# A change to a kernel

A Trainium2 kernel in raw Bass. Each change is traced through the code before it is run; then its result is given, and at the end why.

## The inputs

From the reference program:

~~~python
kernel_name = 'mk_adj_resnorm_d1_adj_r2_4248be'
_drawn_inputs = setup_inputs
def setup_inputs(seed: int=0):
    np.random.seed(seed)
    _w = jnp.asarray
    def _rec_inputs():
        import jax
        import jax.numpy as jnp
        _gk = jax.random.key(seed)
        x = 7.22e-05 + 1 * jax.random.normal(jax.random.fold_in(_gk, 1), (32, 256, 256), jnp.float32)
        _a = jax.random.bernoulli(jax.random.fold_in(_gk, 2), 0.0078125, (32, 256, 256))
        _a = jnp.logical_or(_a, jnp.swapaxes(_a, -1, -2))
        _a = jnp.logical_or(_a, jnp.eye(256, dtype=bool))
        _af = _a.astype(jnp.float32)
        _af = _af * jax.random.uniform(jax.random.fold_in(_gk, 3), (32, 256, 256), jnp.float32, 0.05, 1)
        adj = _af
        return (x, adj)
    x, adj = _rec_inputs()
    def _L0_gnn_setup():
        import jax, jax.numpy as jnp
        import numpy as np
        EPS_LN = 1e-05
        def hypergraph_conv(x, adj, W, b):
            N, C, _ = adj.shape
            H = (adj != 0).astype(x.dtype)
            w = adj.reshape(N, -1)[:, :C]
            xw = jnp.einsum('ncd,hd->nch', x, W)
            Dn = jnp.einsum('nce,ne->nc', H, w)
            Dn = jnp.where(Dn > 0, 1.0 / Dn, 0.0)
            Be = H.sum(axis=1)
            Be = jnp.where(Be > 0, 1.0 / Be, 0.0)
            m = Be[:, :, None] * jnp.einsum('nce,nch->neh', H, xw)
            out = Dn[:, :, None] * jnp.einsum('nce,neh->nch', H, m)
            return out + b
        def layer_norm(x, g, b):
            mu = jnp.mean(x, axis=-1, keepdims=True)
            var = jnp.var(x, axis=-1, keepdims=True)
            return (x - mu) * jax.lax.rsqrt(var + EPS_LN) * g + b
        key = jax.random.key(seed)
        ks = jax.random.split(key, 4)
        N, C, Din, Dh, Dout = (16, 512, 256, 512, 256)
        x = jax.random.normal(ks[0], (N, C, Din), dtype=jnp.float32)
        adj = jax.random.uniform(ks[1], (N, C, C), dtype=jnp.float32, minval=0.1, maxval=1.0)
        W1 = jax.random.normal(ks[2], (Dh, Din), dtype=jnp.float32) * (1.0 / np.sqrt(Din))
        b1 = jnp.zeros((Dh,), dtype=jnp.float32)
        gamma = jnp.ones((Dh,), dtype=jnp.float32)
        beta = jnp.zeros((Dh,), dtype=jnp.float32)
        W2 = jax.random.normal(ks[3], (Dout, Dh), dtype=jnp.float32) * (1.0 / np.sqrt(Dh))
        b2 = jnp.zeros((Dout,), dtype=jnp.float32)
        return {'x': x, 'adj': adj, 'W1': W1, 'b1': b1, 'gamma': gamma, 'beta': beta, 'W2': W2, 'b2': b2}
    _L0_gnn_all = _L0_gnn_setup()
    _L0_gnn_in = {k: v for k, v in _L0_gnn_all.items() if k in ('W1', 'b1', 'gamma', 'beta', 'W2', 'b2')}
    del _L0_gnn_all
    return {'x': x, 'adj': adj, 'L0_gnn_W1': _L0_gnn_in['W1'], 'L0_gnn_b1': _L0_gnn_in['b1'], 'L0_gnn_gamma': _L0_gnn_in['gamma'], 'L0_gnn_beta': _L0_gnn_in['beta'], 'L0_gnn_W2': _L0_gnn_in['W2'], 'L0_gnn_b2': _L0_gnn_in['b2']}
def setup_inputs(seed=0):
    import zlib
    import numpy as np
    out = dict(_drawn_inputs(seed))
    spreads = {'L0_gnn_b1': (0.0, 0.1),
     'L0_gnn_gamma': (1.0, 0.2),
     'L0_gnn_beta': (0.0, 0.1),
     'L0_gnn_b2': (0.0, 0.1)}
    factors = {}
    for name, (base, spread) in spreads.items():
        noise = np.random.default_rng([zlib.crc32(name.encode()), seed]).standard_normal(out[name].shape)
        drawn = base * np.exp(spread * noise) if base else spread * noise
        out[name] = jnp.asarray(drawn.astype(out[name].dtype))
    for name, factor in factors.items():
        out[name] = (out[name] * factor).astype(out[name].dtype)
    return out
~~~

## The kernel

This version passes the check below. Parts that the changes do not touch are left out, as marked.

~~~python
from contextlib import ExitStack
import concourse.bass as bass
from concourse import mybir
ALU = mybir.AluOpType
ACT = mybir.ActivationFunctionType
F32 = mybir.dt.float32
F32R = mybir.dt.float32r
BF16 = mybir.dt.bfloat16
AX_X = mybir.AxisListType.X
P = 128
EPS = 1e-5
TINY = 1.1754944e-38
SUMS = 32
def hypergraph_resnorm_kernel(nc, x, adj, W1, b1, gamma, beta, W2, b2, out):
    N, C, DI = x.shape
    DH = W1.shape[0]
    DO = W2.shape[0]
    CT, ET, DT, HT_, OT = C // P, C // P, DI // P, DH // P, DO // P
    assert C == 2 * P and DI == DO == 2 * P and DH == 4 * P and N % 2 == 0 and N >= 12
    x_rows = x.rearrange("n (p t) d -> n p t d", t=CT)
    adj_rows = adj.rearrange("n (p t) e -> n p t e", t=CT)
    out_rows = out.rearrange("n (p t) d -> n p t d", t=CT)
    with ExitStack() as ctx:
        def sb(name, shape, dt=F32):
            return ctx.enter_context(nc.sbuf_tensor(name, shape, dt))
        def bank(name, shape):
            return ctx.enter_context(nc.psum_tensor(name, shape, F32))
        def sem(name):
            return ctx.enter_context(nc.semaphore(name))
# ... lines 30 to 33 left out
        w1_in = sb("w1_in", [P, HT_, DI])
        w2_in = sb("w2_in", [P, OT, DH])
        gamma_all = sb("gamma_all", [P, DH])
        beta_all = sb("beta_all", [P, DH])
        wrow_in = sb("wrow_in", [N, C])
        b1_all = sb("b1_all", [P, DH])
        b2_all = sb("b2_all", [P, DO])
        edge_w = sb("edge_w", [P, ET, N, 2], F32R)
        w1_hi = sb("w1_hi", [P, DT, DH], F32R)
        w1_lo = sb("w1_lo", [P, DT, DH], F32R)
        w2_g = sb("w2_g", [P, OT, DH])
        w2_part = sb("w2_part", [P, OT, DH // SUMS])
        w2_mean = sb("w2_mean", [P, OT])
        w2_shift = sb("w2_shift", [P, OT])
        w2_c = sb("w2_c", [P, OT, DH])
        w2_b = sb("w2_b", [P, OT, DH])
        beta_part = sb("beta_part", [P, OT, DH // SUMS])
        beta_col = sb("beta_col", [P, OT])
        beta_rep = sb("beta_rep", [P, OT, P])
        w2_hi = sb("w2_hi", [P, HT_, DO], F32R)
        w2_lo = sb("w2_lo", [P, HT_, DO], F32R)
        beta_w2 = sb("beta_w2", [P, DO])
        x_in = [sb(f"x_in{j}", [P, CT, DI]) for j in range(2)]
        adj_in = [sb(f"adj_in{j}", [P, CT, C]) for j in range(2)]
        res = [sb(f"res{j}", [P, CT, DO]) for j in range(2)]
        t_sb = [sb(f"t_sb{j}", [P, CT, DO]) for j in range(2)]
        out_sb = [sb(f"out_sb{j}", [P, CT, DO]) for j in range(2)]
        a_hi = [sb(f"a_hi{j}", [P, CT, C], F32R) for j in range(2)]
        a_lo = [sb(f"a_lo{j}", [P, CT, C], F32R) for j in range(2)]
        node_inv = [sb(f"node_inv{j}", [P, CT]) for j in range(2)]
        h = sb("h", [P, CT, C], BF16)
# ... lines 65 to 71 left out
        hb_lo = sb("hb_lo", [P, ET, C], F32R)
        node_w = sb("node_w", [P, CT])
        node_w1 = sb("node_w1", [P, CT])
        node_r = sb("node_r", [P, CT])
        x_hi = sb("x_hi", [P, CT, DI], F32R)
        x_lo = sb("x_lo", [P, CT, DI], F32R)
# ... lines 78 to 98 left out
        aps = bank("aps", [P, CT, 512])
        qs = bank("qs", [P, 512])
        ts = ctx.enter_context(nc.psum_tensor("ts", [P, 1024], BF16))
# ... lines 102 to 105 left out
        d_ps = aps[:, :, C:C + 2]
        p_ps = aps[:, 0, :].rearrange("p (k c) -> p k c", k=DT)
# ... lines 108 to 136 left out
        s_w2b = sem("s_w2_beta")
        s_bsum = sem("s_beta_sums")
        s_brep = sem("s_beta_rep")
        s_bT = sem("s_beta_w2_spread")
# ... lines 141 to 146 left out
        T_done = sem("T_done")
        A_tile = sem("A_tile")
        P_done = sem("P_done")
        Z_tile = sem("Z_tile")
# ... lines 151 to 153 left out
        ht_tile = sem("ht_tile")
        edge_n1_done = sem("edge_n1_done")
        edge_inv_done = sem("edge_inv_done")
        edge_hi_done = sem("edge_hi_done")
        edge_lo_done = sem("edge_lo_done")
        hb_hi_done = sem("hb_hi_done")
        hb_lo_done = sem("hb_lo_done")
        a_hi_tile = sem("a_hi_tile")
        a_lo_tile = sem("a_lo_tile")
        node_w_done = sem("node_w_done")
        node_w1_done = sem("node_w1_done")
        node_r_done = sem("node_r_done")
        node_inv_done = sem("node_inv_done")
        x_hi_done = sem("x_hi_done")
        x_lo_done = sem("x_lo_done")
        res_b_done = sem("res_b_done")
        res_done = sem("res_done")
        p_hi_done = sem("p_hi_done")
        p_lo_done = sem("p_lo_done")
# ... lines 173 to 190 left out
        def known(m, j):
            return not isinstance(m, int) or 0 <= 2 * m + j < N
        def ones_(m, j):
            return 2 * m + (j + 1)
        def tiles(m, j, t):
            return 4 * m + (2 * j + t + 1)
        def loads(m, j):
            return 16 * m + 16 * (j // 2 + 1)
        def wait(eng, s, value):
            if not isinstance(value, int) or value > 0:
                eng.wait_ge(s, value)
        def run(eng, slot, setup=None, ahead=2):
            slot(-1, 0)
            if setup:
                setup()
            slot(-1, 1)
            for m in range(2):
                slot(m, 0)
                slot(m, 1)
            whole = (N - ahead) // 2
            with eng.Fori(2, whole) as m:
                slot(m, 0)
                slot(m, 1)
            for m in range(whole, N // 2):
                slot(m, 0)
                slot(m, 1)
            slot(N // 2, 0)
            slot(N // 2, 1)
        block = ctx.enter_context(nc.Block())
        @block.sync
        def _(sp):
            def load_x(m, j):
                if known(m, j):
                    sp.dma_start(x_in[j % 2][:, :, :], x_rows[2 * m + j]).then_inc(x_loaded[j % 2], 16)
            def load_adj(m, j):
                if known(m, j):
                    sp.dma_start(adj_in[j % 2][:, :, :], adj_rows[2 * m + j]).then_inc(adj_loaded[j % 2], 16)
            def rows(a):
                return a.rearrange("(a d) -> a d", a=1).broadcast_to([P, a.shape[0]])
# ... lines 230 to 240 left out
            def slot(m, j):
                if known(m, j + 4) and known(m, j + 2):
                    wait(sp, h_done, ones_(m, j + 2))
                    load_adj(m, j + 4)
                if known(m, j + 3) and known(m, j + 1):
                    wait(sp, x_hi_done, ones_(m, j + 1))
                    wait(sp, x_lo_done, ones_(m, j + 1))
                    wait(sp, res_done, ones_(m, j + 1))
                    load_x(m, j + 3)
                if known(m, j - 2):
                    wait(sp, out_tile, tiles(m, j - 2, 1))
                    sp.dma_start(out_rows[2 * m + (j - 2)], out_sb[j % 2][:, :, :]) \
                      .then_inc(out_stored[j % 2], 16)
# ... lines 254 to 257 left out
        def _(pe):
            def transpose_h(m, j):
                wait(pe, h_done, ones_(m, j))
                wait(pe, ht_tile, tiles(m, j - 1, 1))
                for t in range(CT):
                    for k in range(ET):
                        ins = pe.transpose(t_ps[:, k, t * P:(t + 1) * P], h[:, t, k * P:(k + 1) * P],
                                           ident_b[:, :])
                ins.then_inc(T_done, 1)
            def build_a(m, j):
                wait(pe, hb_hi_done, ones_(m, j))
                wait(pe, hb_lo_done, ones_(m, j))
                wait(pe, edge_w_done, ones_(m, j))
                wait(pe, p_lo_done, ones_(m, j - 1))
                wait(pe, node_w_done, ones_(m, j - 1))
                for t in range(CT):
                    at = slice(t * P, (t + 1) * P)
                    for k in range(ET):
                        pe.matmul(aps[:, t, 0:C + 2], ht[:, k, at], hb_hi[:, k, :], start=(k == 0),
                                  stop=False)
                        ins = pe.matmul(a_ps[:, t, :], ht[:, k, at], hb_lo[:, k, :], start=False,
                                        stop=(k == ET - 1))
                    ins.then_inc(A_tile, 1)
            def products(out_, terms):
                for n, (lhs, rhs) in enumerate(terms):
                    ins = pe.matmul(out_, lhs, rhs, start=(n == 0), stop=(n == len(terms) - 1))
                return ins
            def aggregate_x(m, j):
                wait(pe, x_hi_done, ones_(m, j))
                wait(pe, a_hi_tile, tiles(m, j, 1))
                wait(pe, x_lo_done, ones_(m, j))
                wait(pe, a_lo_tile, tiles(m, j, 1))
                wait(pe, node_w_done, ones_(m, j))
                n = j % 2
                for k in range(DT):
                    terms = [(x_hi[:, t, k * P:(k + 1) * P], a[n][:, t, :])
                             for t in range(CT) for a in (a_hi, a_lo)]
                    terms += [(x_lo[:, t, k * P:(k + 1) * P], a_hi[n][:, t, :]) for t in range(CT)]
                    ins = products(p_ps[:, k, :], terms)
                ins.then_inc(P_done, 1)
            def hidden(m, j):
                wait(pe, p_hi_done, ones_(m, j))
                wait(pe, r_lo_tile, tiles(m, j - 1, 1))
                for t in range(CT):
                    at = slice(t * P, (t + 1) * P)
                    for k in range(DT):
                        for w in (w1_hi, w1_lo):
                            pe.matmul(z_ps[t][:, :], p_hi[:, k, at], w[:, k, :],
                                      start=(k == 0 and w is w1_hi), stop=False)
                    if t == 0:
                        wait(pe, p_lo_done, ones_(m, j))
                    for k in range(DT):
                        ins = pe.matmul(z_ps[t][:, :], p_lo[:, k, at], w1_hi[:, k, :], start=False,
                                        stop=(k == DT - 1))
                    ins.then_inc(Z_tile, 1)
            def transpose_r(m, j):
                wait(pe, v_tile, tiles(m, j, 1))
                for t in range(CT):
                    wait(pe, r_tile, tiles(m, j, t))
                    for k in range(HT_):
                        ins = pe.transpose(r_ps[k // 2][:, k % 2, t * P:(t + 1) * P],
                                           r[:, t, k * P:(k + 1) * P], ident[:, :])
                        if t == CT - 1 and k % 2:
                            ins.then_inc(R_half, 1)
            def project(m, j, t):
                wait(pe, y_tile, tiles(m, j - 1, t))
# ... lines 324 to 330 left out
                for k in range(HT_):
                    if t == 0 and k % 2 == 0:
                        wait(pe, r_lo_tile, tiles(m, j, k // 2))
                    ins = pe.matmul(y_ps[t], r_lo[:, k, at], w2_hi[:, k, :], start=False,
                                    stop=(k == HT_ - 1))
                ins.then_inc(Y_tile, 1)
            def aggregate_y(m, j):
                wait(pe, t_tile, tiles(m, j - 1, 1))
                wait(pe, y_hi_tile, tiles(m, j, 1))
                n = j % 2
                for t in range(CT):
                    at = slice(t * P, (t + 1) * P)
                    for k in range(CT):
                        for a in (a_hi, a_lo):
                            pe.matmul(q_ps[:, t, :], a[n][:, k, at], y_hi[:, k, :],
                                      start=(k == 0 and a is a_hi), stop=False)
                    if t == 0:
                        wait(pe, y_lo_tile, tiles(m, j, 1))
                    for k in range(CT):
                        ins = pe.matmul(q_ps[:, t, :], a_hi[n][:, k, at], y_lo[:, k, :], start=False,
                                        stop=(k == CT - 1))
                ins.then_inc(Q_done, 1)
            def setup():
                pe.wait_ge(s_wrow, 16)
                for k in range(ET):
                    ins = pe.transpose(wcol_ps[:, k, :], wrow_in[:, k * P:(k + 1) * P], ident[0:N, 0:N])
                ins.then_inc(s_ewT, 1)
                pe.wait_ge(s_w1, 16)
                for d in range(DT):
                    for k in range(HT_):
                        ins = pe.transpose(w1_ps[d][:, k * P:(k + 1) * P], w1_in[:, k, d * P:(d + 1) * P],
                                           ident[:, :])
                    ins.then_inc(s_w1T, 1)
                pe.wait_ge(s_ewl, 1)
            def setup_w2():
                pe.wait_ge(s_w2c, OT)
                for k in range(HT_):
                    for o in range(OT):
                        ins = pe.transpose(w2_ps[k // 2][:, k % 2, o * P:(o + 1) * P],
                                           w2_c[:, o, k * P:(k + 1) * P], ident[:, :])
                    if k % 2:
                        ins.then_inc(s_w2T, 1)
            def setup_beta():
                pe.wait_ge(s_brep, OT)
                for o in range(OT):
                    ins = pe.transpose(beta_ps[:, o * P:(o + 1) * P], beta_rep[:, o, :], ident[:, :])
                ins.then_inc(s_bT, 1)
            def slot(m, j):
                if known(m, j):
                    if isinstance(m, int) and 2 * m + j == 0:
                        pe.wait_ge(s_w1h, DT)
                        pe.wait_ge(s_w1l, DT)
                    hidden(m, j)
                if isinstance(m, int) and 2 * m + j == 0:
                    setup_w2()
                if known(m, j + 1):
                    build_a(m, j + 1)
                if known(m, j - 1):
                    if isinstance(m, int) and 2 * m + j == 1:
                        pe.wait_ge(s_bw2, 1)
                    aggregate_y(m, j - 1)
                if known(m, j):
                    transpose_r(m, j)
                if known(m, j + 2):
                    transpose_h(m, j + 2)
                if known(m, j + 1):
                    aggregate_x(m, j + 1)
                if isinstance(m, int) and 2 * m + j == 0:
                    pe.wait_ge(s_w2h, 2)
                    pe.wait_ge(s_w2l, 2)
                if known(m, j):
                    project(m, j, 0)
                if isinstance(m, int) and 2 * m + j == 0:
                    setup_beta()
                if known(m, j):
                    project(m, j, 1)
            pe.wait_ge(s_const, 3)
            run(pe, slot, setup)
        @block.vector
        def _(dve):
            def setup():
                dve.wait_ge(s_ewT, 1)
                dve.tensor_copy(edge_w[:, :, :, 0], wcol_ps).then_inc(s_ewh, 1)
                dve.wait_ge(s_ewh, 1)
                dve.tensor_tensor(edge_w[:, :, :, 1], wcol_ps, edge_w[:, :, :, 0].bitcast(F32),
                                  ALU.subtract).then_inc(s_ewl, 1)
                for d in range(DT):
                    dve.wait_ge(s_w1h, d + 1)
                    dve.tensor_tensor(w1_lo[:, d, :], w1_ps[d][:, :], w1_hi[:, d, :].bitcast(F32),
                                      ALU.subtract).then_inc(s_w1l, 1)
            def setup_w2_rows():
                dve.wait_ge(s_w2, 16)
                dve.wait_ge(s_gamma, 16)
                for o in range(OT):
                    dve.tensor_tensor(w2_g[:, o, :], w2_in[:, o, :], gamma_all[:, :],
                                      ALU.mult).then_inc(s_w2g, 1)
                dve.wait_ge(s_w2g, OT)
                dve.tensor_reduce(w2_part[:, :, :], w2_g[:, :, :].rearrange("p o (a b) -> p o a b", b=SUMS),
                                  AX_X, ALU.add).then_inc(s_w2s, 1)
                dve.wait_ge(s_w2s, 1)
                dve.tensor_reduce(w2_mean[:, :], w2_part[:, :, :], AX_X, ALU.add).then_inc(s_w2s, 1)
                dve.wait_ge(s_w2s, 2)
                dve.tensor_scalar(w2_shift[:, :], w2_mean[:, :], -1.0 / DH, None, ALU.mult).then_inc(s_w2s, 1)
                dve.wait_ge(s_w2s, 3)
                for o in range(OT):
                    dve.tensor_scalar(w2_c[:, o, :], w2_g[:, o, :], w2_shift[:, o:o + 1], None,
                                      ALU.add).then_inc(s_w2c, 1)
            def setup_beta():
                dve.wait_ge(s_w2b, OT)
                dve.tensor_reduce(beta_part[:, :, :], w2_b[:, :, :].rearrange("p o (a b) -> p o a b", b=SUMS),
                                  AX_X, ALU.add).then_inc(s_bsum, 1)
                dve.wait_ge(s_bsum, 1)
                dve.tensor_reduce(beta_col[:, :], beta_part[:, :, :], AX_X, ALU.add).then_inc(s_bsum, 1)
            def setup_w2():
                for k in range(2):
                    dve.wait_ge(s_w2h, k + 1)
                    dve.tensor_tensor(w2_lo[:, 2 * k:2 * k + 2, :], w2_ps[k],
                                      w2_hi[:, 2 * k:2 * k + 2, :].bitcast(F32),
                                      ALU.subtract).then_inc(s_w2l, 1)
            def setup_beta_row():
                dve.wait_ge(s_bT, 1)
                dve.tensor_copy(beta_w2[:, :], beta_ps).then_inc(s_bw2, 1)
            def conv1_out(m, j, t):
                if t == 0:
                    wait(dve, node_inv_done, ones_(m, j))
                    wait(dve, R_half, tiles(m, j - 1, 1))
                    if isinstance(m, int) and 2 * m + j == 0:
                        dve.wait_ge(s_b1, 16)
                wait(dve, r_tile, tiles(m, j - 1, t))
                wait(dve, Z_tile, tiles(m, j, t))
                dve.scalar_tensor_tensor(v[:, t, :], z_ps[t][:, :], node_inv[j % 2][:, t:t + 1],
                                         b1_all[:, :], ALU.mult, ALU.add).then_inc(v_tile, 1)
            def stats1(m, j, t):
                wait(dve, r_tile, tiles(m, j, t))
                wait(dve, mv_done, ones_(m, j - 1))
                dve.bn_stats(st[:, t, :], r[:, t, :]).then_inc(st1_tile, 1)
            def stats2(m, j, t):
                wait(dve, t_tile, tiles(m, j, t))
                wait(dve, mv_done, ones_(m, j + 1))
                dve.bn_stats(st[:, CT + t, :], t_sb[j % 2][:, t, :]).then_inc(st2_tile, 1)
            def columns(m, j):
                return (0 if known(m, j) else CT), (2 * CT if known(m, j - 2) else CT)
            def before_means(m, j):
                if known(m, j):
                    wait(dve, st1_tile, tiles(m, j, 1))
                if known(m, j - 2):
                    wait(dve, st2_tile, tiles(m, j - 2, 1))
                wait(dve, sd_done, ones_(m, j - 1))
                wait(dve, newton_a_done, ones_(m, j - 1))
                wait(dve, shift_done, ones_(m, j - 3))
            def means(m, j):
                a, b = columns(m, j)
                for c in range(a, b):
                    ins = dve.bn_aggr(mv[:, c, :], st[:, c, :])
                ins.then_inc(mv_done, 1)
            def invert(m, j):
                a, b = columns(m, j)
                wait(dve, sd_done, ones_(m, j))
                wait(dve, rstd_done, ones_(m, j - 1))
                dve.reciprocal(sd_inv[:, a:b], sd[:, a:b]).then_inc(sd_inv_done, 1)
            def newton1(m, j):
                a, b = columns(m, j)
                wait(dve, sd_inv_done, ones_(m, j))
                wait(dve, newton_b_done, ones_(m, j - 1))
                dve.scalar_tensor_tensor(newton_a[:, a:b], mv[:, a:b, 1], EPS, sd_inv[:, a:b],
                                         ALU.add, ALU.mult).then_inc(newton_a_done, 1)
            def newton2(m, j):
                a, b = columns(m, j)
                wait(dve, newton_a_done, ones_(m, j))
                wait(dve, rstd_done, ones_(m, j - 1))
                dve.scalar_tensor_tensor(newton_b[:, a:b], newton_a[:, a:b], -0.5, sd_inv[:, a:b],
                                         ALU.mult, ALU.mult).then_inc(newton_b_done, 1)
            def newton3(m, j):
                a, b = columns(m, j)
                wait(dve, newton_b_done, ones_(m, j))
                if known(m, j - 1):
                    wait(dve, y_tile, tiles(m, j - 1, 1))
                wait(dve, out_tile, tiles(m, j - 3, 1))
                dve.scalar_tensor_tensor(rstd[:, a:b], newton_b[:, a:b], 1.5, sd_inv[:, a:b],
                                         ALU.add, ALU.mult).then_inc(rstd_done, 1)
            def shifts(m, j):
                wait(dve, rstd_done, ones_(m, j))
                wait(dve, out_tile, tiles(m, j - 3, 1))
                dve.scalar_tensor_tensor(shift[:, :], mv[:, CT:, 0], -1.0, rstd[:, CT:],
                                         ALU.mult, ALU.mult).then_inc(shift_done, 1)
            def conv2_out(m, j, t):
                if t == 0:
                    wait(dve, Q_done, ones_(m, j))
                    wait(dve, res_done, ones_(m, j))
                wait(dve, out_tile, tiles(m, j - 2, t))
                dve.scalar_tensor_tensor(t_sb[j % 2][:, t, :], q_ps[:, t, :], node_inv[j % 2][:, t:t + 1],
                                         res[j % 2][:, t, :], ALU.mult, ALU.add).then_inc(t_tile, 1)
            def split_r(m, j, k):
                wait(dve, r_hi_tile, tiles(m, j, k))
                wait(dve, Y_tile, tiles(m, j - 1, 1))
                dve.tensor_tensor(r_lo[:, 2 * k:2 * k + 2, :], r_ps[k],
                                  r_hi[:, 2 * k:2 * k + 2, :].bitcast(F32), ALU.subtract).then_inc(r_lo_tile, 1)
            def split_a(m, j, t):
                wait(dve, a_hi_tile, tiles(m, j, t))
                if t == 0:
                    wait(dve, Q_done, ones_(m, j - 2))
                dve.tensor_tensor(a_lo[j % 2][:, t, :], a_ps[:, t, :], a_hi[j % 2][:, t, :].bitcast(F32),
                                  ALU.subtract).then_inc(a_lo_tile, 1)
            def project_out(m, j, t):
                if t == 0:
                    wait(dve, rstd_done, ones_(m, j))
                if isinstance(m, int) and 2 * m + j == 0:
                    dve.wait_ge(s_bw2, 1)
                wait(dve, Y_tile, tiles(m, j, t))
                wait(dve, y_lo_tile, tiles(m, j - 1, t))
                wait(dve, y_hi_tile, tiles(m, j - 1, t))
                dve.scalar_tensor_tensor(y[:, t, :], y_ps[t], rstd[:, t:t + 1], beta_w2[:, :],
                                         ALU.mult, ALU.add).then_inc(y_tile, 1)
            def node_weight(m, j):
                wait(dve, A_tile, tiles(m, j, 1))
                wait(dve, node_inv_done, ones_(m, j - 1))
                dve.tensor_reduce(node_w[:, :], d_ps, AX_X, ALU.add).then_inc(node_w_done, 1)
            def node_guard(m, j):
                wait(dve, node_w_done, ones_(m, j))
                dve.tensor_scalar(node_w1[:, :], node_w[:, :], TINY, None, ALU.max).then_inc(node_w1_done, 1)
            def node_recip(m, j):
                wait(dve, node_w1_done, ones_(m, j))
                dve.reciprocal(node_r[:, :], node_w1[:, :]).then_inc(node_r_done, 1)
            def node_inverse(m, j):
                wait(dve, node_r_done, ones_(m, j))
                wait(dve, t_tile, tiles(m, j - 2, 1))
                dve.scalar_tensor_tensor(node_inv[j % 2][:, :], node_w[:, :], 0.0, node_r[:, :],
                                         ALU.is_gt, ALU.mult).then_inc(node_inv_done, 1)
            def incidence(m, j):
                wait(dve, adj_loaded[j % 2], loads(m, j))
                wait(dve, T_done, ones_(m, j - 1))
                dve.tensor_scalar(h[:, :, :], adj_in[j % 2][:, :, :], 0.0, None,
                                  ALU.not_equal).then_inc(h_done, 1)
            def edge_weight(m, j):
                if isinstance(m, int) and 2 * m + j == 0:
                    dve.wait_ge(s_ewl, 1)
                wait(dve, A_tile, tiles(m, j - 1, 1))
                if isinstance(m, int):
                    w = edge_w[:, :, 2 * m + j, :]
                else:
                    w = edge_w[:, :, bass.ds(2 * m + j, 1), :].rearrange("p k n h -> p k (n h)")
                dve.tensor_scalar(hb_hi[:, :, C:C + 2], w.bitcast(F32), 1.0, None, ALU.mult) \
                   .then_inc(edge_w_done, 1)
            def edge_guard(m, j):
                wait(dve, ht_tile, tiles(m, j, 1))
                dve.tensor_scalar(edge_n1[:, :], edge_n[:, :], 1.0, None, ALU.max).then_inc(edge_n1_done, 1)
            def edge_recip(m, j):
                wait(dve, edge_n1_done, ones_(m, j))
                dve.reciprocal(edge_inv[:, :], edge_n1[:, :]).then_inc(edge_inv_done, 1)
            def split_p(m, j):
                wait(dve, p_hi_done, ones_(m, j))
                wait(dve, Z_tile, tiles(m, j - 1, 1))
                dve.tensor_tensor(p_lo[:, :, :], p_ps, p_hi[:, :, :].bitcast(F32),
                                  ALU.subtract).then_inc(p_lo_done, 1)
            def slot(m, j):
                first = isinstance(m, int) and 2 * m + j == 0
                rows = known(m, j) or known(m, j - 2)
                if known(m, j - 1):
                    project_out(m, j - 1, 1)
                if known(m, j - 2):
                    stats2(m, j - 2, 1)
                if known(m, j + 1):
                    edge_weight(m, j + 1)
                if known(m, j + 2):
                    incidence(m, j + 2)
                if first:
                    setup_w2_rows()
                if known(m, j):
                    conv1_out(m, j, 0)
                    conv1_out(m, j, 1)
                    if first:
                        setup_beta()
                        setup_w2()
                    stats1(m, j, 0)
                if known(m, j + 1):
                    split_a(m, j + 1, 0)
                if known(m, j):
                    stats1(m, j, 1)
                if known(m, j + 1):
                    split_a(m, j + 1, 1)
                    node_weight(m, j + 1)
                if rows:
                    before_means(m, j)
                if known(m, j - 1):
                    conv2_out(m, j - 1, 0)
                elif rows:
                    dve.memset(spare[:, j:j + 1], 0.0)
                if rows:
                    means(m, j)
                if known(m, j - 1):
# ... lines 621 to 627 left out
                if rows:
                    newton1(m, j)
                if known(m, j + 1):
                    node_guard(m, j + 1)
                if known(m, j + 2):
                    edge_guard(m, j + 2)
                if rows:
                    newton2(m, j)
                if known(m, j + 1):
                    split_p(m, j + 1)
                if rows:
                    newton3(m, j)
                if known(m, j + 1):
                    node_recip(m, j + 1)
                if known(m, j + 2):
                    edge_recip(m, j + 2)
                if first:
                    setup_beta_row()
                if known(m, j):
                    project_out(m, j, 0)
                if known(m, j - 2):
                    shifts(m, j)
                if known(m, j + 1):
                    node_inverse(m, j + 1)
                if known(m, j - 1):
                    stats2(m, j - 1, 0)
            run(dve, slot, setup)
        @block.scalar
        def _(act):
            def setup():
                for d in range(DT):
                    act.wait_ge(s_w1T, d + 1)
                    act.copy(w1_hi[:, d, :], w1_ps[d][:, :]).then_inc(s_w1h, 1)
            def setup_w2():
                for k in range(2):
                    act.wait_ge(s_w2T, k + 1)
                    act.copy(w2_hi[:, 2 * k:2 * k + 2, :], w2_ps[k]).then_inc(s_w2h, 1)
            def incidence(m, j, k):
                if k == 0:
                    wait(act, T_done, ones_(m, j))
                    wait(act, A_tile, tiles(m, j - 1, 1))
                    wait(act, hb_lo_done, ones_(m, j - 1))
                    wait(act, hb_hi_done, ones_(m, j - 1))
                    wait(act, edge_n1_done, ones_(m, j - 1))
                act.activation(ht[:, k, :], t_ps[:, k, :], ACT.Copy,
                               accum_out=edge_n[:, k:k + 1]).then_inc(ht_tile, 1)
            def y_high(m, j, t):
                wait(act, y_tile, tiles(m, j, t))
                wait(act, Q_done, ones_(m, j - 1))
                act.copy(y_hi[:, t, :], y[:, t, :]).then_inc(y_hi_tile, 1)
            def relu(m, j, t):
                wait(act, v_tile, tiles(m, j, t))
                wait(act, R_half, tiles(m, j - 1, 1))
                wait(act, st1_tile, tiles(m, j - 1, t))
                act.activation(r[:, t, :], v[:, t, :], ACT.Relu).then_inc(r_tile, 1)
            def r_high(m, j, k):
                wait(act, R_half, tiles(m, j, k))
                wait(act, Y_tile, tiles(m, j - 1, 1))
                act.copy(r_hi[:, 2 * k:2 * k + 2, :], r_ps[k]).then_inc(r_hi_tile, 1)
            def deviations(m, j):
                a, b = (0 if known(m, j) else CT), (2 * CT if known(m, j - 2) else CT)
                wait(act, mv_done, ones_(m, j))
                wait(act, sd_inv_done, ones_(m, j - 1))
                act.activation(sd[:, a:b], mv[:, a:b, 1], ACT.Sqrt, bias=eps[:, 0:1]).then_inc(sd_done, 1)
            def a_high(m, j, t):
                wait(act, A_tile, tiles(m, j, t))
                if t == 0:
                    wait(act, Q_done, ones_(m, j - 2))
                act.copy(a_hi[j % 2][:, t, :], a_ps[:, t, :]).then_inc(a_hi_tile, 1)
            def p_high(m, j):
                wait(act, P_done, ones_(m, j))
                wait(act, Z_tile, tiles(m, j - 1, 1))
                act.copy(p_hi[:, :, :], p_ps).then_inc(p_hi_done, 1)
            def normalise(m, j, t):
                if t == 0:
                    wait(act, shift_done, ones_(m, j))
                    wait(act, out_stored[j % 2], loads(m, j - 2))
                act.activation(out_sb[j % 2][:, t, :], t_sb[j % 2][:, t, :], ACT.Identity,
                               bias=shift[:, t:t + 1], scale=rstd[:, CT + t:CT + t + 1]).then_inc(out_tile, 1)
            def x_high(m, j):
                wait(act, x_loaded[j % 2], loads(m, j))
                wait(act, P_done, ones_(m, j - 1))
                act.copy(x_hi[:, :, :], x_in[j % 2][:, :, :]).then_inc(x_hi_done, 1)
            def slot(m, j):
                if known(m, j - 1):
                    y_high(m, j - 1, 1)
                if known(m, j + 1):
                    x_high(m, j + 1)
                if known(m, j):
                    relu(m, j, 0)
                if known(m, j + 1):
                    a_high(m, j + 1, 0)
                if known(m, j):
                    relu(m, j, 1)
                if known(m, j + 1):
                    a_high(m, j + 1, 1)
                if isinstance(m, int) and 2 * m + j == 0:
                    setup_w2()
                if known(m, j):
                    r_high(m, j, 0)
                    r_high(m, j, 1)
                if known(m, j) or known(m, j - 2):
                    deviations(m, j)
                if known(m, j + 2):
                    incidence(m, j + 2, 0)
                    incidence(m, j + 2, 1)
                if known(m, j + 1):
                    p_high(m, j + 1)
                if known(m, j - 2):
                    normalise(m, j - 2, 0)
                    normalise(m, j - 2, 1)
                if known(m, j):
                    y_high(m, j, 0)
            act.wait_ge(s_const, 3)
            act.activation(sd[:, :], ones[:, 0:2 * CT], ACT.Sqrt, bias=eps[:, 0:1]).then_inc(s_root, 1)
            act.wait_ge(s_root, 1)
            run(act, slot, setup)
        @block.gpsimd
        def _(pool):
            def setup_beta():
                pool.wait_ge(s_w2, 16)
                pool.wait_ge(s_beta, 16)
                for o in range(OT):
                    pool.tensor_tensor(w2_b[:, o, :], w2_in[:, o, :], beta_all[:, :],
                                       ALU.mult).then_inc(s_w2b, 1)
            def setup_beta_rep():
                pool.wait_ge(s_bsum, 2)
                for o in range(OT):
                    pool.tensor_scalar(beta_rep[:, o, :], ones[:, :], beta_col[:, o:o + 1], 1.0,
                                       ALU.mult, ALU.mult).then_inc(s_brep, 1)
            def y_low(m, j, t):
                wait(pool, y_hi_tile, tiles(m, j, t))
                wait(pool, y_tile, tiles(m, j, t))
                wait(pool, Q_done, ones_(m, j - 1))
                pool.tensor_tensor(y_lo[:, t, :], y[:, t, :], y_hi[:, t, :].bitcast(F32),
                                   ALU.subtract).then_inc(y_lo_tile, 1)
            def hb_high(m, j):
                wait(pool, edge_inv_done, ones_(m, j))
                wait(pool, ht_tile, tiles(m, j, 1))
                wait(pool, A_tile, tiles(m, j - 1, 1))
                pool.tensor_tensor(hb_hi[:, :, 0:C], ht[:, :, :].bitcast(F32),
                                   edge_inv[:, :].unsqueeze(2).broadcast_to([P, ET, C]),
                                   ALU.mult).then_inc(hb_hi_done, 1)
            def edge_split(m, j):
                wait(pool, edge_inv_done, ones_(m, j))
                pool.tensor_tensor(edge_inv_hi[:, :], edge_inv[:, :], ones[:, 0:ET],
                                   ALU.mult).then_inc(edge_hi_done, 1)
                wait(pool, edge_hi_done, ones_(m, j))
                pool.tensor_tensor(edge_inv_lo[:, :], edge_inv[:, :], edge_inv_hi[:, :].bitcast(F32),
                                   ALU.subtract).then_inc(edge_lo_done, 1)
            def hb_low(m, j):
                wait(pool, edge_lo_done, ones_(m, j))
                wait(pool, A_tile, tiles(m, j - 1, 1))
                pool.tensor_tensor(hb_lo[:, :, :], ht[:, :, :].bitcast(F32),
                                   edge_inv_lo[:, :].unsqueeze(2).broadcast_to([P, ET, C]),
                                   ALU.mult).then_inc(hb_lo_done, 1)
            def x_low(m, j):
                wait(pool, x_hi_done, ones_(m, j))
                wait(pool, x_loaded[j % 2], loads(m, j))
                wait(pool, P_done, ones_(m, j - 1))
                pool.tensor_tensor(x_lo[:, :, :], x_in[j % 2][:, :, :], x_hi[:, :, :].bitcast(F32),
                                   ALU.subtract).then_inc(x_lo_done, 1)
            def residual(m, j):
                if isinstance(m, int) and 2 * m + j == 0:
                    pool.wait_ge(s_b2, 16)
                wait(pool, x_loaded[j % 2], loads(m, j))
                wait(pool, res_done, ones_(m, j - 1))
                pool.tensor_tensor(res_b[:, :, :], x_in[j % 2][:, :, :],
                                   b2_all[:, :].unsqueeze(1).broadcast_to([P, CT, DO]), ALU.add).then_inc(res_b_done, 1)
                wait(pool, res_b_done, ones_(m, j))
                wait(pool, t_tile, tiles(m, j - 2, 1))
                pool.tensor_tensor(res[j % 2][:, :, :], res_b[:, :, :], x_in[j % 2][:, :, :],
                                   ALU.add).then_inc(res_done, 1)
            def slot(m, j):
                i = 2 * m + j if isinstance(m, int) else None
                if known(m, j - 1):
                    y_low(m, j - 1, 1)
                if i == 0:
                    setup_beta_rep()
                    residual(m, j)
                if known(m, j + 1):
                    x_low(m, j + 1)
                    if i == -1:
                        setup_beta()
                    else:
                        residual(m, j + 1)
                if known(m, j + 2):
                    hb_high(m, j + 2)
                    edge_split(m, j + 2)
                    hb_low(m, j + 2)
                if known(m, j):
                    y_low(m, j, 0)
# ... lines 820 to 829 left out
_INS = ["x", "adj", "L0_gnn_W1", "L0_gnn_b1", "L0_gnn_gamma", "L0_gnn_beta", "L0_gnn_W2", "L0_gnn_b2"]
def kernel(**inputs):
# ... lines 832 to 837 left out
    for name in _INS:
        a = _np.ascontiguousarray(inputs[name])
        arrays[f"in_{name}_dram"] = a
        args.append(nc.dram_tensor(f"in_{name}_dram", a.shape, _mybir.dt.from_np(a.dtype),
                                   kind="ExternalInput").ap())
    shape = arrays["in_x_dram"].shape
    args.append(nc.dram_tensor("out_0_dram", shape, _mybir.dt.from_np(_np.dtype("float32")),
# ... lines 845 to 849 left out
~~~

## The check

Each version is built for the chip and then run in the instruction-level simulator with its race detector on. The run must end, and the outputs must be finite and agree with the reference within bounds. A version can fail by a data race, a semaphore race, a deadlock, NaN or inf, wrong values, a read of memory that it has not written, or a refusal by the build. The simulator fills memory that was never written with NaN and refuses most reads of bytes that still belong to an earlier tile.

## Change 1, to the kernel above

~~~diff
--- before.py
+++ after.py
@@ -47,7 +47,6 @@
         w2_shift = sb("w2_shift", [P, OT])
         w2_c = sb("w2_c", [P, OT, DH])
         w2_b = sb("w2_b", [P, OT, DH])
-        beta_part = sb("beta_part", [P, OT, DH // SUMS])
         beta_col = sb("beta_col", [P, OT])
         beta_rep = sb("beta_rep", [P, OT, P])
         w2_hi = sb("w2_hi", [P, HT_, DO], F32R)
@@ -160,7 +159,7 @@
         hb_lo_done = sem("hb_lo_done")
         a_hi_tile = sem("a_hi_tile")
         a_lo_tile = sem("a_lo_tile")
-        node_w_done = sem("node_w_done")
+        node_w_tile = sem("node_w_tile")
         node_w1_done = sem("node_w1_done")
         node_r_done = sem("node_r_done")
         node_inv_done = sem("node_inv_done")
@@ -269,7 +268,7 @@
                 wait(pe, hb_lo_done, ones_(m, j))
                 wait(pe, edge_w_done, ones_(m, j))
                 wait(pe, p_lo_done, ones_(m, j - 1))
-                wait(pe, node_w_done, ones_(m, j - 1))
+                wait(pe, node_w_tile, tiles(m, j - 1, 1))
                 for t in range(CT):
                     at = slice(t * P, (t + 1) * P)
                     for k in range(ET):
@@ -278,22 +277,24 @@
                         ins = pe.matmul(a_ps[:, t, :], ht[:, k, at], hb_lo[:, k, :], start=False,
                                         stop=(k == ET - 1))
                     ins.then_inc(A_tile, 1)
-            def products(out_, terms):
-                for n, (lhs, rhs) in enumerate(terms):
-                    ins = pe.matmul(out_, lhs, rhs, start=(n == 0), stop=(n == len(terms) - 1))
-                return ins
             def aggregate_x(m, j):
                 wait(pe, x_hi_done, ones_(m, j))
+                wait(pe, x_lo_done, ones_(m, j))
                 wait(pe, a_hi_tile, tiles(m, j, 1))
-                wait(pe, x_lo_done, ones_(m, j))
-                wait(pe, a_lo_tile, tiles(m, j, 1))
-                wait(pe, node_w_done, ones_(m, j))
+                wait(pe, a_lo_tile, tiles(m, j, 0))
+                wait(pe, node_w_tile, tiles(m, j, 0))
                 n = j % 2
                 for k in range(DT):
-                    terms = [(x_hi[:, t, k * P:(k + 1) * P], a[n][:, t, :])
-                             for t in range(CT) for a in (a_hi, a_lo)]
-                    terms += [(x_lo[:, t, k * P:(k + 1) * P], a_hi[n][:, t, :]) for t in range(CT)]
-                    ins = products(p_ps[:, k, :], terms)
+                    at = slice(k * P, (k + 1) * P)
+                    for t in range(CT):
+                        for xx in (x_hi, x_lo):
+                            pe.matmul(p_ps[:, k, :], xx[:, t, at], a_hi[n][:, t, :],
+                                      start=(t == 0 and xx is x_hi), stop=False)
+                    for t in range(CT):
+                        if k == 0 and t == 1:
+                            wait(pe, a_lo_tile, tiles(m, j, 1))
+                        ins = pe.matmul(p_ps[:, k, :], x_hi[:, t, at], a_lo[n][:, t, :], start=False,
+                                        stop=(t == CT - 1))
                 ins.then_inc(P_done, 1)
             def hidden(m, j):
                 wait(pe, p_hi_done, ones_(m, j))
@@ -381,20 +382,20 @@
                         pe.wait_ge(s_w1h, DT)
                         pe.wait_ge(s_w1l, DT)
                     hidden(m, j)
-                if isinstance(m, int) and 2 * m + j == 0:
-                    setup_w2()
-                if known(m, j + 1):
-                    build_a(m, j + 1)
                 if known(m, j - 1):
                     if isinstance(m, int) and 2 * m + j == 1:
                         pe.wait_ge(s_bw2, 1)
                     aggregate_y(m, j - 1)
+                if known(m, j + 1):
+                    build_a(m, j + 1)
                 if known(m, j):
                     transpose_r(m, j)
                 if known(m, j + 2):
                     transpose_h(m, j + 2)
                 if known(m, j + 1):
                     aggregate_x(m, j + 1)
+                if isinstance(m, int) and 2 * m + j == -1:
+                    setup_w2()
                 if isinstance(m, int) and 2 * m + j == 0:
                     pe.wait_ge(s_w2h, 2)
                     pe.wait_ge(s_w2l, 2)
@@ -424,6 +425,7 @@
                 for o in range(OT):
                     dve.tensor_tensor(w2_g[:, o, :], w2_in[:, o, :], gamma_all[:, :],
                                       ALU.mult).then_inc(s_w2g, 1)
+            def setup_w2_centre():
                 dve.wait_ge(s_w2g, OT)
                 dve.tensor_reduce(w2_part[:, :, :], w2_g[:, :, :].rearrange("p o (a b) -> p o a b", b=SUMS),
                                   AX_X, ALU.add).then_inc(s_w2s, 1)
@@ -435,12 +437,6 @@
                 for o in range(OT):
                     dve.tensor_scalar(w2_c[:, o, :], w2_g[:, o, :], w2_shift[:, o:o + 1], None,
                                       ALU.add).then_inc(s_w2c, 1)
-            def setup_beta():
-                dve.wait_ge(s_w2b, OT)
-                dve.tensor_reduce(beta_part[:, :, :], w2_b[:, :, :].rearrange("p o (a b) -> p o a b", b=SUMS),
-                                  AX_X, ALU.add).then_inc(s_bsum, 1)
-                dve.wait_ge(s_bsum, 1)
-                dve.tensor_reduce(beta_col[:, :], beta_part[:, :, :], AX_X, ALU.add).then_inc(s_bsum, 1)
             def setup_w2():
                 for k in range(2):
                     dve.wait_ge(s_w2h, k + 1)
@@ -541,12 +537,12 @@
                 wait(dve, y_hi_tile, tiles(m, j - 1, t))
                 dve.scalar_tensor_tensor(y[:, t, :], y_ps[t], rstd[:, t:t + 1], beta_w2[:, :],
                                          ALU.mult, ALU.add).then_inc(y_tile, 1)
-            def node_weight(m, j):
-                wait(dve, A_tile, tiles(m, j, 1))
+            def node_weight(m, j, t):
+                wait(dve, a_hi_tile, tiles(m, j, t))
                 wait(dve, node_inv_done, ones_(m, j - 1))
-                dve.tensor_reduce(node_w[:, :], d_ps, AX_X, ALU.add).then_inc(node_w_done, 1)
+                dve.tensor_reduce(node_w[:, t:t + 1], d_ps[:, t, :], AX_X, ALU.add).then_inc(node_w_tile, 1)
             def node_guard(m, j):
-                wait(dve, node_w_done, ones_(m, j))
+                wait(dve, node_w_tile, tiles(m, j, 1))
                 dve.tensor_scalar(node_w1[:, :], node_w[:, :], TINY, None, ALU.max).then_inc(node_w1_done, 1)
             def node_recip(m, j):
                 wait(dve, node_w1_done, ones_(m, j))
@@ -583,7 +579,7 @@
                 dve.tensor_tensor(p_lo[:, :, :], p_ps, p_hi[:, :, :].bitcast(F32),
                                   ALU.subtract).then_inc(p_lo_done, 1)
             def slot(m, j):
-                first = isinstance(m, int) and 2 * m + j == 0
+                i = 2 * m + j if isinstance(m, int) else None
                 rows = known(m, j) or known(m, j - 2)
                 if known(m, j - 1):
                     project_out(m, j - 1, 1)
@@ -593,22 +589,20 @@
                     edge_weight(m, j + 1)
                 if known(m, j + 2):
                     incidence(m, j + 2)
-                if first:
+                if i == -1:
                     setup_w2_rows()
                 if known(m, j):
                     conv1_out(m, j, 0)
                     conv1_out(m, j, 1)
-                    if first:
-                        setup_beta()
-                        setup_w2()
                     stats1(m, j, 0)
+                    stats1(m, j, 1)
                 if known(m, j + 1):
                     split_a(m, j + 1, 0)
-                if known(m, j):
-                    stats1(m, j, 1)
-                if known(m, j + 1):
+                    node_weight(m, j + 1, 0)
                     split_a(m, j + 1, 1)
-                    node_weight(m, j + 1)
+                    node_weight(m, j + 1, 1)
+                if i == -1:
+                    setup_w2_centre()
                 if rows:
                     before_means(m, j)
                 if known(m, j - 1):
@@ -634,21 +628,23 @@
                 if rows:
                     newton2(m, j)
                 if known(m, j + 1):
+                    node_recip(m, j + 1)
+                if known(m, j + 2):
+                    edge_recip(m, j + 2)
+                if known(m, j + 1):
                     split_p(m, j + 1)
                 if rows:
                     newton3(m, j)
                 if known(m, j + 1):
-                    node_recip(m, j + 1)
-                if known(m, j + 2):
-                    edge_recip(m, j + 2)
-                if first:
+                    node_inverse(m, j + 1)
+                if i == -1:
+                    setup_w2()
+                if i == 0:
                     setup_beta_row()
                 if known(m, j):
                     project_out(m, j, 0)
                 if known(m, j - 2):
                     shifts(m, j)
-                if known(m, j + 1):
-                    node_inverse(m, j + 1)
                 if known(m, j - 1):
                     stats2(m, j - 1, 0)
             run(dve, slot, setup)
@@ -662,6 +658,11 @@
                 for k in range(2):
                     act.wait_ge(s_w2T, k + 1)
                     act.copy(w2_hi[:, 2 * k:2 * k + 2, :], w2_ps[k]).then_inc(s_w2h, 1)
+            def setup_beta():
+                act.wait_ge(s_w2b, OT)
+                for o in range(OT):
+                    act.activation(w2_b[:, o, :], w2_b[:, o, :], ACT.Copy,
+                                   accum_out=beta_col[:, o:o + 1]).then_inc(s_bsum, 1)
             def incidence(m, j, k):
                 if k == 0:
                     wait(act, T_done, ones_(m, j))
@@ -715,14 +716,10 @@
                     x_high(m, j + 1)
                 if known(m, j):
                     relu(m, j, 0)
+                    relu(m, j, 1)
                 if known(m, j + 1):
                     a_high(m, j + 1, 0)
-                if known(m, j):
-                    relu(m, j, 1)
-                if known(m, j + 1):
                     a_high(m, j + 1, 1)
-                if isinstance(m, int) and 2 * m + j == 0:
-                    setup_w2()
                 if known(m, j):
                     r_high(m, j, 0)
                     r_high(m, j, 1)
@@ -733,6 +730,9 @@
                     incidence(m, j + 2, 1)
                 if known(m, j + 1):
                     p_high(m, j + 1)
+                if isinstance(m, int) and 2 * m + j == -1:
+                    setup_w2()
+                    setup_beta()
                 if known(m, j - 2):
                     normalise(m, j - 2, 0)
                     normalise(m, j - 2, 1)
@@ -803,8 +803,8 @@
                 if known(m, j - 1):
                     y_low(m, j - 1, 1)
                 if i == 0:
+                    residual(m, j)
                     setup_beta_rep()
-                    residual(m, j)
                 if known(m, j + 1):
                     x_low(m, j + 1)
                     if i == -1:
~~~

### Trace

1. Hunks in order.
   - `beta_part` is dropped.
   - `node_w_done` becomes `node_w_tile`.
   - `build_a` waits `node_w_tile` at `tiles(m, j - 1, 1)`.
   - `products` goes, and `aggregate_x` has new term order and waits (`aps` bank 0).
   - PE slot: `aggregate_y` goes before `build_a`, and `setup_w2` moves to index -1.
   - DVE: `setup_w2_centre` is split off, `setup_beta` is removed, `node_weight` is per tile, `setup_w2` and the W2 rows move to -1, and `stats1`, `node_recip`, `edge_recip` and `node_inverse` move.
   - ACT: a new `setup_beta` writes `w2_b` and `beta_col`, both `relu` calls precede `a_high`, and `setup_w2` moves to -1.
   - Pool: `residual(0)` precedes `setup_beta_rep`.

2. Names. The printed waits on the old semaphore (`build_a`, `aggregate_x`, `node_guard`) are all renamed. The printed readers of `beta_part`, `first` and `products` are gone. Parts of `project` and the DVE `slot` are left out. The printed tail of `project` runs its own `pe.matmul` with `start=False`.

3. Counts. For node 0 at `(-1, 2)`, `tiles(-1, 2, 0)` = -4+4+1 = 1 and tile 1 gives 2. `build_a(-1, 2)` waits for `tiles(-1, 1, 1)` = 0, which is skipped. `build_a(0, 1)` waits for 2. In the loop at m=3, `build_a(3, 2)` (node 8) waits for `tiles(3, 1, 1)` = 16, two per node for nodes 0 to 7. At N=32, node 31 in slot 30 waits for `tiles(15, 0, 1)` = 62 = 31 nodes × 2. The counts agree.

4. Does `aggregate_x` overwrite PSUM still being read? `p_ps` is `aps[:, 0, :]`, all 512 columns of bank 0, covering `a_ps[:, 0]` and `d_ps[:, 0]`. Between `build_a` and `aggregate_x` its bank 0 readers are `a_high(0)`, `split_a(0)` and `node_weight(0)`. The waits `a_hi_tile` tile 1, `a_lo_tile` tile 0 and `node_w_tile` tile 0 cover them. `split_a(1)` and `node_weight(1)` may still run, but in bank 1, and the Trainium skill's PSUM page says different banks do not collide. The next `build_a` writes bank 1 only after `node_w_tile` tile 1. The tile 1 read by `split_a` was awaited inside `aggregate_x` at `k == 0 and t == 1`.

5. Are the sums the same? For each k there are hi·hi, lo·hi and hi·lo over t=0,1, six products. `start` is true only at t=0 with `x_hi`, and `stop` at the final t=1. The k=1 start clears bank 0 bits after the k=0 group has ended, and data stays. `x_lo_done` is awaited up front, and `a_lo` tile 1 before its first use.

6. `node_weight(t)` waits for `a_hi_tile`. `a_high(t)` itself waits for `A_tile`, so the matmuls have finished, and ACT has finished reading bank t before DVE reads it. The `[P, 2]` to `[P, 1]` reduce is legal from PSUM. Reuse of `node_w` is held by `node_inv_done` of the previous node, which follows `node_recip` too.

7. Does the PE reorder make a cycle? In slot i, `aggregate_y(i-1)` needs `t_tile(i-2)` from DVE slot i-1, and `y_hi`/`y_lo` of i-1, made at the heads of ACT and Pool slot i from `project_out(i-1, 1)`. Those need only PE slot i-1. `hb_high(i+1)` in Pool slot i-1 needs `A_tile(i)`, also from slot i-1. Nothing there needs `build_a(i+1)`. `a_high(i+1)` needs `Q_done(i-1)`, now issued sooner.

8. ACT and DVE in slot i: conv1_out ×2, relu ×2, stats1 ×2, then `a_high` and `split_a`. `relu` needs `v_tile` and earlier nodes' `R_half` and `st1_tile`, none of which depends on `a_high(i+1)`. The order closes.

9. Slot -1. DVE runs W2 rows, split and node weight for node 0, centre, guards, reciprocals, `split_p(0)`, `node_inverse(0)`, then `setup_w2`. PE runs build_a(0), transpose_h(1), aggregate_x(0), then `setup_w2` on `s_w2c`. ACT runs a_high(0), incidence(1), p_high(0), then `setup_w2` on `s_w2T`, then `setup_beta` on `s_w2b`, which Pool gives after `x_low(0)`. `edge_recip(1)` needs ht of node 1, which needs `hb_lo_done` for node 0 from Pool slot -2. No loop is formed.

10. Which bank holds `w2_ps`? Its line is left out. The passing order wrote it between `hidden(0)` and `build_a(1)`. DVE waited on the centring before `conv1_out`, so it cannot be z. `transpose_r(0)`, `build_a(1)` and `transpose_h(2)` followed without waiting for its copies, which argues against r, aps and ts. Slot 0 writes only those before PE's `s_w2h` and `s_w2l` waits. Could `w1_ps` share it, given that `s_w1l` is now awaited later? `s_w2c` comes from DVE instructions behind every `w1_lo` on a strict FIFO queue, and each `w1_lo` waited for `s_w1h`. `wcol_ps` is closed by `s_ewl`.

11. `setup_beta` on ACT: in-place fp32 Copy over 512 columns of SBUF with an fp32 `[P, 1]` accumulator, the same form as `incidence`. `s_w2b` at 2 orders Pool's writes first, and no other printed code reads `w2_b`. `s_bsum` rises twice and Pool waits for 2, so both columns are ready. `residual(0)` first needs only `s_b2` and x. PE's `setup_beta` waits on `s_brep`.

12. The centre step waits `s_w2g` at 2, and its `s_w2s` steps 1, 2, 3 are unchanged.

13. Moved DVE steps. `edge_recip(i+2)` overwrites `edge_inv` while Pool may read node i+1? `edge_guard(i+2)` needs `ht_tile(i+2)`, and ACT waited `hb_hi_done` and `hb_lo_done` of i+1, the latter after `edge_split`. `node_inverse(i+1)` waits `t_tile` of node i-1; `conv2_out(i-1, 0)` is printed earlier, and the second tile's call is in the left-out lines, with none printed after them. `conv1_out(i)` reads the other parity of `node_inv`.

14. Weighing: no fault was found. The riskiest new access is `aggregate_x` writing all of bank 0 before tile 1 is split; `wait(pe, node_w_tile, tiles(m, j, 0))` with the `a_lo_tile` tile 0 wait closes it. The residual doubt is the unseen PSUM aliases and left-out lines. The forecast is a pass.

Verdict before the run: it passes the check (chance of passing: 88 in 100).

### Result

The version passed the check.

## Why change 1 passed

A near version failed with a data race:

~~~text
PsumBankConflict: PSUM bank conflict (core 0): Activation READ(aps) and the earlier DVE READ(aps) both use PSUM bank 5, partitions 0-31, and nothing orders them: the earlier instruction is DVE instruction #13 and engine Activation is only synchronized with DVE instructions through #8.
Prior Instruction I-1131 : DVE TensorReduce wait:S[A_tile]>=2 out=[dt.float32@node_w_set:[[2, 128], [1, 2]]] in=[dt.float32@aps_set+256:[[1024, 128], [512, 2], [1, 2]]] op=AluOpType.add axis=AxisListType.X  update:S[node_w_done]++1
[cut]
~~~

From that version to this one:

~~~diff
--- before.py
+++ after.py
@@ -160,5 +160,5 @@
         a_hi_tile = sem("a_hi_tile")
         a_lo_tile = sem("a_lo_tile")
-        node_w_done = sem("node_w_done")
+        node_w_tile = sem("node_w_tile")
         node_w1_done = sem("node_w1_done")
         node_r_done = sem("node_r_done")
@@ -269,5 +269,5 @@
                 wait(pe, edge_w_done, ones_(m, j))
                 wait(pe, p_lo_done, ones_(m, j - 1))
-                wait(pe, node_w_done, ones_(m, j - 1))
+                wait(pe, node_w_tile, tiles(m, j - 1, 1))
                 for t in range(CT):
                     at = slice(t * P, (t + 1) * P)
@@ -283,5 +283,5 @@
                 wait(pe, a_hi_tile, tiles(m, j, 1))
                 wait(pe, a_lo_tile, tiles(m, j, 0))
-                wait(pe, node_w_done, ones_(m, j))
+                wait(pe, node_w_tile, tiles(m, j, 0))
                 n = j % 2
                 for k in range(DT):
@@ -538,10 +538,10 @@
                 dve.scalar_tensor_tensor(y[:, t, :], y_ps[t], rstd[:, t:t + 1], beta_w2[:, :],
                                          ALU.mult, ALU.add).then_inc(y_tile, 1)
-            def node_weight(m, j):
-                wait(dve, A_tile, tiles(m, j, 1))
+            def node_weight(m, j, t):
+                wait(dve, a_hi_tile, tiles(m, j, t))
                 wait(dve, node_inv_done, ones_(m, j - 1))
-                dve.tensor_reduce(node_w[:, :], d_ps, AX_X, ALU.add).then_inc(node_w_done, 1)
+                dve.tensor_reduce(node_w[:, t:t + 1], d_ps[:, t, :], AX_X, ALU.add).then_inc(node_w_tile, 1)
             def node_guard(m, j):
-                wait(dve, node_w_done, ones_(m, j))
+                wait(dve, node_w_tile, tiles(m, j, 1))
                 dve.tensor_scalar(node_w1[:, :], node_w[:, :], TINY, None, ALU.max).then_inc(node_w1_done, 1)
             def node_recip(m, j):
@@ -599,6 +599,7 @@
                 if known(m, j + 1):
                     split_a(m, j + 1, 0)
-                    node_weight(m, j + 1)
+                    node_weight(m, j + 1, 0)
                     split_a(m, j + 1, 1)
+                    node_weight(m, j + 1, 1)
                 if i == -1:
                     setup_w2_centre()
~~~

The easiest place to break is the `d_ps` read, because `d_ps = aps[:, :, C:C + 2]` shares each bank with the `a_ps` columns that `a_high` reads on ACT.

In the near version one reduce took `d_ps` whole, with input `aps_set+256:[[1024, 128], [512, 2], [1, 2]]`, so it read both tiles' banks. It stood between `split_a(m, j + 1, 0)` and `split_a(m, j + 1, 1)`. Its own wait was `S[A_tile]>=2`, which proves only that the matmuls ended. `split_a` tile 0 had proved only the first `a_high`. Nothing ordered the reduce with the second ACT copy. The message names two reads of bank 5; the ACT side is likely `a_high(..., 1)`.

Here `node_weight(m, j, t)` reads only `d_ps[:, t, :]`, after `wait(dve, a_hi_tile, tiles(m, j, t))`. That count comes from the `a_high` copy of the same tile, so ACT has left the bank. Before change 1 the whole reduce followed `split_a(..., 1)`, whose `a_hi_tile` wait on the same in-order queue protected it.

The deciding rule is in the message and in the Trainium skill's PSUM page: two engines may not use one bank and quadrant at once, and two reads count.

On a chip. No chip run of this version is shown, and a pass in the simulator leaves that open.

The trace in hindsight. The forecast was right. Step 6 decided it: `a_high(t)` waits for `A_tile`, and DVE then waits for `a_hi_tile`, so matmul and ACT read are both over before the reduce. Step 4 covered the later overwrite by `aggregate_x`. 

Recounted: the waits 1, 2, 16 and 62 in step 3, and the six products in step 5, hold.

Step 10 inferred the bank of `w2_ps` from the old order, since its line is left out. Step 13 relied on the unprinted second `conv2_out` call. The pass settles for the simulator that neither place produced a reported conflict. Step 14 ranked the bank 0 overwrite above the shared read that failed in the near version.

To carry over. When a PSUM read is moved between per-tile steps, list every bank its access pattern spans and check that its wait, or an earlier wait on its queue, covers the other engine's last read of each (or that the other engine waits for this read), since in the near version the wait on the matmuls alone did not.
